# A change to a kernel

A Trainium2 kernel in raw Bass. Each change is traced through the code before it is run; then its result is given, and at the end why.

## The inputs

The reference program's inputs, by name, type and shape:

~~~text
x: float32 [128, 64, 128]
ctx_1024: float32 [128, 64, 128]
mask_BxS2_bf1: bool [128, 64]
L0_attn_W_qkv: float32 [3072, 128]
L0_attn_b_qkv: float32 [3072]
L0_attn_W_o: float32 [128, 1024]
L0_attn_b_o: float32 [128]
L0_xattn_Wq: float32 [128, 128]
L0_xattn_bq: float32 [128]
L0_xattn_Wk: float32 [128, 128]
L0_xattn_bk: float32 [128]
L0_xattn_Wv: float32 [128, 128]
L0_xattn_bv: float32 [128]
L0_xattn_Wo: float32 [128, 128]
L0_xattn_bo: float32 [128]
L0_ffn_weight: float32 [128, 128]
L0_ffn_ln_gamma: float32 [128]
L0_ffn_ln_beta: float32 [128]
L1_attn_W_basis: float32 [64, 128]
L1_attn_W_v: float32 [128, 128]
L1_attn_b_v: float32 [128]
L1_attn_W_o: float32 [128, 128]
L1_attn_b_o: float32 [128]
L1_xattn_ln_x_g: float32 [128]
L1_xattn_ln_x_b: float32 [128]
L1_xattn_ln_l_g: float32 [128]
L1_xattn_ln_l_b: float32 [128]
L1_xattn_qn_g: float32 [64]
L1_xattn_kn_g: float32 [64]
L1_xattn_Wq: float32 [128, 1024]
L1_xattn_Wkv: float32 [128, 2048]
L1_xattn_Wout: float32 [1024, 128]
L1_xattn_bout: float32 [128]
L1_ffn_Wg: float32 [8, 128]
L1_ffn_We: float32 [8, 128, 128]
L1_ffn_be: float32 [8, 128]
~~~

## The kernel

This version passes the check below. Parts that the changes do not touch are left out, as marked.

~~~python
from contextlib import ExitStack
import numpy as np
import concourse.bass as bass
from concourse import mybir
F32, F16, U32, U8 = mybir.dt.float32, mybir.dt.float16, mybir.dt.uint32, mybir.dt.uint8
ALU = mybir.AluOpType
ACT = mybir.ActivationFunctionType
AX = mybir.AxisListType
P = 128
B, S, D = 128, 64, 128
NH, DH = 16, 64
NP = NH // 2
INNER = NH * DH
TILES = 4
G = B * S // (TILES * P)
GT = TILES * P
# ... lines 17 to 19 left out
R = 64
# ... lines 21 to 39 left out
    at, out = 0, {}
# ... lines 41 to 49 left out
    def __init__(self, sem, per, lead=0):
        self.sem, self.per, self.lead = sem, per, lead
    def at(self, g, n):
        return g * self.per + (n + self.lead)
class Chain:
    def __init__(self, eng, sem):
        self.eng, self.sem, self.n = eng, sem, 0
# ... lines 57 to 63 left out
def decoder(nc, x, ctx_t, ctx, mask_t, weights_a, weights_b, weights_ab, be, consts, consts16, out):
# ... lines 65 to 68 left out
    with ExitStack() as stack:
# ... lines 70 to 75 left out
        pa = ps("pa", [P, 1024])
        pb = ps("pb", [P, 1024])
        pc = ps("pc", [P, 1024])
        pd = ps("pd", [P, 512])
        pe_ = ps("pe", [P, 512])
# ... lines 81 to 86 left out
        def w(name, a=0, b=None):
            c, buffer = ((ACOL, wts) if name in ACOL else (BCOL, wts) if name in BCOL else (ABCOL, wts_ab))
            c = c[name]
            return buffer[:, c.start + a:c.start + b if b is not None else c.stop]
# ... lines 91 to 93 left out
        ident = k("ident")
        state = sb("state", [P, G * GT])
        fstat = sb("fstat", [P, G * 2 * TILES])
        qblk = sb("qblk", [P, NP, 2, GT])
        kt = sb("kt", [P, NP, GT])
        v = sb("v", [P, 2, INNER])
        st = sb("st", [P, 2, 1024])
        zt = sb("zt", [P, NP, GT])
        pblk = sb("pblk", [P, NH, 2, S])
# ... lines 103 to 106 left out
        res = sb("res", [P, TILES, D])
# ... lines 108 to 120 left out
        def tiny(*shape):
            n = int(np.prod(shape))
            a = small[:, used[0]:used[0] + n]
            used[0] += n
            names = "abc"[:len(shape)]
            if len(shape) > 1:
                a = a.rearrange(f"p ({' '.join(names)}) -> p {' '.join(names)}", **dict(zip(names[1:], shape[1:])))
            return a
        ssq, lnv, rms = tiny(TILES), tiny(TILES), tiny(TILES)
        mx, sm, rs = tiny(2, NH), tiny(2, NH), tiny(2, NH)
        stats, mv = tiny(TILES, 6), tiny(TILES, 2)
        statsx, mvx = tiny(TILES, 6), tiny(TILES, 2)
        lnx, rstdx = tiny(TILES), tiny(TILES)
# ... lines 134 to 140 stand in the diff
        mqs = tiny(4)
        rz = tiny(NP, 2)
        rk = tiny(4, NH)
        rkl = tiny(4, NH)
        gqk = tiny(1)
        ffs = tiny(8)
        lg = tiny(TILES, E8)
        top = tiny(TILES, E8)
        topi = tiny(TILES, E8)
        selc = tiny(TILES, E8)
        selc2 = tiny(TILES, E8)
        cw = tiny(TILES, E8)
        p1, p2 = tiny(TILES), tiny(TILES)
        ix = tiny(TILES, 2)
# ... lines 155 to 161 left out
        latt, cwt, tl = kq[0:R, 0:GT], kq[0:E8, GT:2 * GT], kq[:, 2 * GT:3 * GT]
        x4 = kq[:, 3 * GT:4 * GT].rearrange("p (t c) -> p t c", c=D)
        cn = kq[:, 4 * GT:5 * GT].rearrange("p (t c) -> p t c", c=D)
        v1, z1 = kq[:, 5 * GT:6 * GT], kq[:, 6 * GT:7 * GT]
        s1, p1t = stx[:, 0:GT], stx[:, GT:2 * GT]
        x3, x5, x6 = x1, x_in, zx
        ztf = zt[:, :, :].rearrange("p a n -> p (a n)")
# ... lines 169 to 175 stand in the diff
        sqk = [pflat[:, 512 * i:512 * i + 512] for i in range(2)]
        def flat(a):
            return a[:, :, :].rearrange("p t c -> p (t c)")
        def hview(a, n=S):
            return a.rearrange("p (h n) -> p h n", n=n)
        def over(a, n):
            return a.unsqueeze(2).broadcast_to([a.shape[0], a.shape[1], n])
# ... lines 183 to 211 left out
        x3_stat, x3_rstd, x3_ready, x3_turned, x3t_ready, x3b_ready = (
            sig("x3_stat"), sig("x3_rstd"), sig("x3_ready"), sig("x3_turned"), sig("x3t_ready"), sig("x3b_ready"))
        lat_made, lat_kept, v1_made, v1_kept = sig("lat_made"), sig("lat_kept"), sig("v1_made"), sig("v1_kept")
# ... lines 215 to 220 left out
        yq_made, yq_squared, yq_sum, yq_root, yq_scaled, yq_turned, yq_a, yq_v = (
            sig("yq_made", TILES), sig("yq_squared", TILES), sig("yq_sum", TILES), sig("yq_root", TILES),
            sig("yq_scaled", TILES), sig("yq_turned", TILES), sig("yq_a", TILES), sig("yq_v", TILES))
# ... lines 224 to 227 left out
        yv_made, yv_kept, ys_made, ys_scaled, yp_ready, yl_made, yl_inv, yz_made, yz_kept, yo_made = (
# ... lines 229 to 273 left out
        def _(pe):
# ... lines 275 to 280 left out
            def pass_a(a, x):
                def context():
                    pe.wait_ge(c_loaded.sem, c_loaded.at(x, 16))
                    ctxt = flat(c_in)
                    pe.matmul(pc[:, 512:1024], w("xk"), ctxt, start=True, stop=True).then_inc(kx_made.sem, 1)
# ... lines 286 to 297 left out
                def queries_x():
                    pe.wait_ge(x1t_ready.sem, x1t_ready.at(x, 1))
                    pe.matmul(pe_[:, :], w("xq"), tx[:, :], start=True, stop=True).then_inc(qx_made.sem, 1)
# ... lines 301 to 436 left out
            def pass_b(m, n):
                def turn_xn():
                    pe.wait_ge(xn_ready.sem, xn_ready.at(n, 1))
                    if m is not None:
                        pe.wait_ge(cn_kept.sem, cn_kept.at(n, 0))
                    turn(pe_, nrm, xn_turned)
                def quantised():
                    pe.wait_ge(xq_ready.sem, xq_ready.at(n, 1))
                    pe.wait_ge(between.sem, 1)
                    for t in range(TILES):
                        last = pe.matmul(pe_[:, t * P:(t + 1) * P], tT[:, t * P:(t + 1) * P], wq[:, :],
                                         start=True, stop=True)
                    last.then_inc(f_made.sem, 1)
                def turn_x3():
                    pe.wait_ge(x3_ready.sem, x3_ready.at(n, 1))
                    turn(pe_, x3, x3_turned)
                def latents_1():
                    pe.wait_ge(x3t_ready.sem, x3t_ready.at(n, 1))
                    pe.matmul(pe_[0:R, :], w("basis"), tT[:, :], start=True, stop=True).then_inc(lat_made.sem, 1)
                def values_1():
                    pe.wait_ge(lat_kept.sem, lat_kept.at(n, 1))
                    for t in range(TILES):
                        last = pe.matmul(pe_[:, t * P:(t + 1) * P], tT[:, t * P:(t + 1) * P], w("v1"),
                                         start=True, stop=True)
                    last.then_inc(v1_made.sem, 1)
                def scores_1():
                    pe.wait_ge(v1_kept.sem, v1_kept.at(n, 1))
                    pe.matmul(pe_[:, :], ident16, causal_1, start=True, stop=False, skip_group_check=True)
                    for t in range(TILES):
                        a = slice(t * P, (t + 1) * P)
                        last = pe.matmul(pe_[:, a], latt[:, a], latt[:, a], start=False, stop=(t == TILES - 1),
                                         skip_group_check=True)
                    last.then_inc(s1_made.sem, 1)
                def turn_p1():
                    pe.wait_ge(p1_ready.sem, p1_ready.at(n, 1))
                    for t in range(TILES):
                        last = pe.transpose(pe_[:, t * P:(t + 1) * P], s1[:, t * P:(t + 1) * P], ident)
                    last.then_inc(p1_turned.sem, 1)
                def attend_1():
                    pe.wait_ge(p1t_ready.sem, p1t_ready.at(n, 1))
                    for t in range(TILES):
                        last = pe.matmul(pe_[:, t * P:(t + 1) * P], v1[:, t * P:(t + 1) * P],
                                         p1t[:, t * P:(t + 1) * P], start=True, stop=True)
                    last.then_inc(z1_made.sem, 1)
                def project_1():
                    pe.wait_ge(z1_kept.sem, z1_kept.at(n, 1))
                    for t in range(TILES):
                        last = pe.matmul(pe_[:, t * P:(t + 1) * P], z1[:, t * P:(t + 1) * P], w("o1"),
                                         start=True, stop=True)
                    last.then_inc(o1_made.sem, 1)
                def turn_ln():
                    pe.wait_ge(ln_ready.sem, ln_ready.at(n, 1))
                    turn(pe_, nrm, ln_turned)
                def turn_cn():
                    pe.wait_ge(cn_ready.sem, cn_ready.at(n, 1))
                    pe.wait_ge(ln_kept.sem, ln_kept.at(n, 1))
                    turn(pe_, cn, cn_turned)
                def queries(t):
                    dst = (pa, pc)[t % 2]
                    if t == 0:
# ... lines 497 to 530 stand in the diff
                    pe.matmul(pd[row:row + 32, :], k("sel", 32 * (u % 2), 32 * (u % 2) + 32), sqk[u % 2],
                              start=(u % 2 == 0), stop=(u % 2 == 1), skip_group_check=True).then_inc(yk_summed.sem, 1)
                def turn_sums(c):
                    pe.wait_ge(yk_sum_kept.sem, yk_sum_kept.at(m, c + 1))
                    for i in range(4):
# ... lines 536 to 542 stand in the diff
                                         w("yv", 512 * h, 512 * h + 512), start=True, stop=True)
                    last.then_inc(yv_made.sem, 1)
# ... lines 545 to 551 stand in the diff
                        last = pe.matmul(pc[:, P * p:P * p + P], kt[:, p, at:at + P],
                                         qblk[:, p, :, S * b:S * b + S], start=True, stop=True)
                    last.then_inc(ys_made.sem, 1)
                def attend_y(b):
                    pe.wait_ge(yp_ready.sem, yp_ready.at(m, b + 1))
                    pr = hview(st[:, b % 2, :])
                    if b % 4 == 0:
                        pe.wait_ge(yk_mean.sem, yk_mean.at(m, b // 4 + 1))
                    if b >= 1:
                        pe.wait_ge(yl_inv.sem, yl_inv.at(m, b))
                    for e in range(2):
                        last = pe.matmul(pd[S * e:S * e + S, :], k("ones", 0, S), pr[:, e:NH:2, :],
# ... lines 564 to 566 left out
                    if b >= 1:
                        pe.wait_ge(yz_kept.sem, yz_kept.at(m, b))
                    for p in range(NP):
                        last = pe.matmul(pb[:, P * p:P * p + P], v[:, b % 2, P * p:P * p + P],
                                         st[:, b % 2, P * p:P * p + P], start=True, stop=True)
                    last.then_inc(yz_made.sem, 1)
                def project_y(t):
                    if t == 0:
                        pe.wait_ge(yv_kept.sem, yv_kept.at(m, SEQ))
                    pe.wait_ge(yz_kept.sem, yz_kept.at(m, 2 * t + 2))
                    for p in range(NP):
                        last = pe.matmul(pa[:, t * P:t * P + P], zt[:, p, t * P:t * P + P],
# ... lines 579 to 581 left out
                def gate():
# ... lines 583 to 585 left out
                    for t in range(TILES):
                        last = pe.matmul(pc[:, E8 * t:E8 * t + E8], tx[:, t * P:(t + 1) * P], w("gate"),
                                         start=True, stop=True)
                    last.then_inc(gate_made.sem, 1)
                def experts(t):
                    dst = (pa, pb)[t % 2]
# ... lines 592 to 597 left out
                def expert_bias():
                    pe.wait_ge(cw_ready.sem, cw_ready.at(m, 1))
                    for t in range(TILES):
                        last = pe.transpose(pc[0:E8, 512 + t * P:512 + (t + 1) * P], cw[:, t, :], ident)
                    last.then_inc(cw_turned.sem, 1)
                    pe.wait_ge(cwt_ready.sem, cwt_ready.at(m, 1))
                    for t in range(TILES):
# ... lines 605 to 638 stand in the diff
                            if i == 0:
                                scores_1()
                            if i == 2:
                                turn_p1()
                            if i == 3:
# ... lines 644 to 666 left out
        def _(act):
# ... lines 668 to 670 left out
            def pass_a(a, x):
                own = Chain(act, act_own)
                def rms_root():
                    act.wait_ge(x_loaded.sem, x_loaded.at(a, 16))
                    act.wait_ge(n_turned.sem, n_turned.at(a, 0))
                    for t in range(TILES):
                        last = act.activation(nrm[:, t, :], x_in[:, t, :], ACT.Square, accum_out=ssq[:, t:t + 1])
                    own(last)
                    own(act.activation(lnv, ssq, ACT.Ln, scale=1.0 / D, bias=k("eps0")))
                    act.activation(rms, lnv, ACT.Exp, scale=-0.5).then_inc(rms_ready.sem, 1)
                def keep_q(p):
                    act.wait_ge(q_made.sem, q_made.at(a, p + 1))
                    for e in range(2):
                        r = slice(DH * e, DH * e + DH)
                        last = act.activation(qblk[r, p, e, :], pa[r, 512 * (p % 2):512 * (p % 2) + 512],
                                              ACT.Identity, bias=w("bq0", p, p + 1)[r])
                    last.then_inc(q_kept.sem, 1)
                def exps(t):
                    act.wait_ge(s_shifted.sem, s_shifted.at(a, t + 1))
                    act.activation(st[:, t % 2, :], st[:, t % 2, :], ACT.Exp).then_inc(s_exp.sem, 1)
# ... lines 691 to 698 left out
                def keep_z(t):
                    act.wait_ge(z_made.sem, z_made.at(a, t + 1))
                    act.activation(zta[t % 2].rearrange("p a n -> p (a n)"), pa[:, :],
                                   ACT.Copy).then_inc(z_kept.sem, 1)
                def keep_x1t():
                    act.wait_ge(x1_turned.sem, x1_turned.at(x, 1))
                    act.activation(tx[:, :], pe_[:, :], ACT.Copy).then_inc(x1t_ready.sem, 1)
# ... lines 706 to 711 left out
                def exps_x(t):
                    act.wait_ge(sx_shifted.sem, sx_shifted.at(x, t + 1))
                    act.activation(stx[:, :], stx[:, :], ACT.Exp).then_inc(sx_exp.sem, 1)
                def keep_px(t):
                    act.wait_ge(px_turned.sem, px_turned.at(x, t + 1))
                    act.activation(pt[t % 2][:, 0:4, :].rearrange("p a n -> p (a n)"), pb[:, 0:512],
                                   ACT.Copy).then_inc(px_a.sem, 1)
                def keep_zxt():
                    act.wait_ge(zx_turned.sem, zx_turned.at(x, 1))
                    act.activation(tx[:, :], pe_[:, :], ACT.Copy).then_inc(zxt_ready.sem, 1)
                def root(n, before, eps, log, means, dst, signal):
                    act.wait_ge(before.sem, before.at(n, 1))
                    own(act.activation(log, means[:, :, 1], ACT.Ln, bias=k(eps)))
                    act.activation(dst, log, ACT.Exp, scale=-0.5).then_inc(signal.sem, 1)
# ... lines 726 to 735 left out
                if a is not None:
                    for p in range(5, NP):
                        keep_q(p)
# ... lines 739 to 755 left out
                if x is not None:
                    root(x, r2_ready, "eps5", lnx, mvx, rstdx, rstd2)
                    root(x, stat3, "eps3", lnx, mvx, rstdf, rstd3)
# ... lines 759 to 765 left out
            def pass_b(m, n):
                own = Chain(act, act_own)
                def root(i, before, log, means, dst, signal):
                    act.wait_ge(before.sem, before.at(i, 1))
                    own(act.activation(log, means[:, :, 1], ACT.Ln, bias=k("eps5")))
                    act.activation(dst, log, ACT.Exp, scale=-0.5).then_inc(signal.sem, 1)
                def root_n(before, signal):
                    root(n, before, lnx, mvx, rstdx, signal)
                def keep(dst, src, before, signal, **affine):
                    act.wait_ge(before.sem, before.at(n, 1))
                    act.activation(dst, src, ACT.Identity if affine else ACT.Copy, **affine).then_inc(signal.sem, 1)
                def exp_1():
                    act.wait_ge(s1_shifted.sem, s1_shifted.at(n, 1))
                    act.activation(s1, s1, ACT.Exp, scale=R ** -0.5).then_inc(s1_exp.sem, 1)
                def keep_ln():
                    if m is not None:
                        act.wait_ge(yq_made.sem, yq_made.at(m, TILES))
                    keep(tl, pe_[:, :], ln_turned, ln_kept, scale=w("gl"), bias=w("bl"))
                def keep_cn():
# ... lines 785 to 803 stand in the diff
                    act.activation(st[:, 0, 0:512], pd[:, :], ACT.Copy).then_inc(yk_sum_kept.sem, 1)
                def key_root(c):
                    act.wait_ge(yk_mean.sem, yk_mean.at(m, c + 1))
                    own(act.activation(rkl, rk, ACT.Ln))
                    act.activation(rk, rkl, ACT.Exp, scale=-0.5).then_inc(yk_root.sem, 1)
                def keep_v(b):
                    act.wait_ge(yv_made.sem, yv_made.at(m, b + 1))
                    if b >= 2:
                        act.wait_ge(yz_made.sem, yz_made.at(m, b - 1))
                    act.activation(v[:, b % 2, :], pa[:, :], ACT.Copy).then_inc(yv_kept.sem, 1)
                def exps(b):
                    if b == 0:
                        act.wait_ge(x4b_ready.sem, x4b_ready.at(m, 1))
                    act.wait_ge(ys_scaled.sem, ys_scaled.at(m, b + 1))
                    act.activation(st[:, b % 2, :], st[:, b % 2, :], ACT.Exp,
                                   bias=mbl[:, b:b + 1]).then_inc(yp_ready.sem, 1)
                def inverse(b):
                    act.wait_ge(yl_made.sem, yl_made.at(m, b + 1))
                    if b >= 2:
# ... lines 823 to 857 stand in the diff
                                exp_1()
                            if i == 2:
                                keep(p1t, pe_[:, :], p1_turned, p1t_ready)
                            if i == 3:
                                keep(z1, pe_[:, :], z1_made, z1_kept, bias=w("bv1"))
# ... lines 863 to 866 left out
                        if n is not None and c == 1 and i == 1:
                            root_n(cn_stat, cn_rstd)
                        if n is not None and c == 0 and i == 4:
                            root_n(x4_stat, x4_rstd)
                if m is not None:
                    root(m, x5_stat, lnv, mv, rstd, x5_rstd)
                    act.wait_ge(gap_ready.sem, gap_ready.at(m, 1))
                    act.activation(p2, p2, ACT.Exp).then_inc(gap_exp.sem, 1)
                    act.wait_ge(cw_turned.sem, cw_turned.at(m, 1))
                    act.activation(cwt, pc[0:E8, 512:1024], ACT.Copy).then_inc(cwt_ready.sem, 1)
# ... lines 877 to 883 left out
        def _(pool):
            pool.memset(qblk[:, :, :, :], 0.0)
# ... lines 886 to 890 left out
            def pass_a(a, x):
                own = Chain(pool, pool_own)
                def residual():
                    pool.wait_ge(x_loaded.sem, x_loaded.at(a, 16))
                    pool.wait_ge(stat1.sem, stat1.at(a, 0))
                    pool.tensor_tensor(xb[:, :, :], x_in[:, :, :], tiled(w("ro0"), TILES),
                                       ALU.add).then_inc(xb_ready.sem, 1)
                def residual_x():
                    pool.wait_ge(x1_ready.sem, x1_ready.at(x, 1))
                    pool.wait_ge(r2_ready.sem, r2_ready.at(x, 0))
                    pool.tensor_tensor(xbx[:, :, :], x1[:, :, :], tiled(w("rxo"), TILES),
                                       ALU.add).then_inc(x1b_ready.sem, 1)
                def bias_vx():
                    pool.wait_ge(vx_masked.sem, vx_masked.at(x, 1))
                    pool.tensor_tensor(vdata, vdata, tiled(vbias, SEQ).rearrange("p b (i n) -> p b i n", n=16),
                                       ALU.add).then_inc(vx_ready.sem, 1)
# ... lines 907 to 911 left out
                def ffn_input():
# ... lines 913 to 918 left out
                    for t in range(TILES):
                        last = pool.tensor_scalar(y[:, t, :], x2[:, t, :], mvx[:, t, 0:1], rstdf[:, t:t + 1],
# ... lines 921 to 923 left out
                    pool.tensor_tensor(y[:, :, :], y[:, :, :], tiled(w("rfb"), TILES), ALU.add).then_inc(peak_done.sem, 1)
# ... lines 925 to 943 left out
            pool.partition_all_reduce(ffs[:, 2:3], ffs[:, 0:1], P, bass.bass_isa.ReduceOp.add).then_inc(peak_all.sem, 1)
            def pass_b(m, n):
                own = Chain(pool, pool_own)
                def residual_m():
# ... lines 948 to 952 left out
                    pool.tensor_tensor(xbx[:, :, :], x4, tiled(w("ryo"), TILES), ALU.add).then_inc(x4b_ready.sem, 1)
                def ffn_input():
                    if m is not None:
                        pool.wait_ge(x3_stat.sem, x3_stat.at(n, 0))
# ... lines 957 to 965 left out
                    pool.tensor_tensor(nrm[:, :, :], nrm[:, :, :], tiled(w("rfb"), TILES), ALU.add).then_inc(xn_ready.sem, 1)
                def residual_n():
                    pool.wait_ge(x3_ready.sem, x3_ready.at(n, 1))
                    if m is not None:
# ... lines 970 to 979 stand in the diff
                    pool.tensor_tensor(sqk[0], kt[:, p, :], kt[:, p, :], ALU.mult).then_inc(yk_squared_p.sem, 1)
                def place_latents():
                    pool.wait_ge(ln_kept.sem, ln_kept.at(n, 1))
                    if m is not None:
                        pool.wait_ge(yv_made.sem, yv_made.at(m, SEQ))
                    pool.sem_inc(pool_hold, 1)
                    pool.tensor_copy(kvt[:, :, S:2 * S], hview(tl)).then_inc(lat_placed.sem, 1)
                if n is not None:
                    ffn_input()
                if m is not None:
                    residual_m()
                if n is not None:
                    residual_n()
                if m is not None:
                    for c in range(2):
                        for p in range(0, NP, 2):
                            square(c, p)
                if n is not None:
                    place_latents()
                own.done()
            pass_b(None, 0)
            with pool.Fori(0, G - 1) as g:
                pass_b(g, g + 1)
            pass_b(G - 1, None)
        @block.vector
        def _(dve):
# ... lines 1006 to 1012 left out
            dve.tensor_scalar(maskb[0:S, :], mask8[:, :], -1.0, 1e30, ALU.add, ALU.mult).then_inc(setup.sem, 1)
            def pass_a(a, x):
# ... lines 1015 to 1022 left out
                def norm_apply(n, dst, src, means, root, before, signal):
                    dve.wait_ge(before.sem, before.at(n, 1))
                    for t in range(TILES):
                        last = dve.tensor_scalar(dst[:, t, :], src[:, t, :], means[:, t, 0:1], root[:, t:t + 1],
                                                 ALU.subtract, ALU.mult)
                    last.then_inc(signal.sem, 1)
                def normalise():
                    dve.wait_ge(rms_ready.sem, rms_ready.at(a, 1))
                    dve.tensor_tensor(nrm[:, :, :], x_in[:, :, :], over(rms, D), ALU.mult).then_inc(n_ready.sem, 1)
# ... lines 1032 to 1034 left out
                def keep_k(p):
                    dve.wait_ge(k_made.sem, k_made.at(a, p + 1))
                    dve.tensor_scalar(kt[:, p, :], pc[:, 512 * (p % 2):512 * (p % 2) + 512], w("bk0", p, p + 1), None,
                                      ALU.add).then_inc(k_kept.sem, 1)
                def keep_v(t):
                    dve.wait_ge(v_made.sem, v_made.at(a, t + 1))
                    dve.tensor_tensor(v[:, t % 2, :], pa[:, :], w("rv0"), ALU.add).then_inc(v_kept.sem, 1)
                def shift(t):
                    dve.wait_ge(s_made.sem, s_made.at(a, t + 1))
                    own(dve.tensor_reduce(mx[:, t % 2, :], hview(pc[:, :]), AX.X, ALU.max))
                    if t >= 2:
                        dve.wait_ge(p_ready.sem, p_ready.at(a, t - 1))
                    dve.tensor_tensor(hview(st[:, t % 2, :]), hview(pc[:, :]), over(mx[:, t % 2, :], S),
                                      ALU.subtract).then_inc(s_shifted.sem, 1)
                def sums(t):
# ... lines 1050 to 1053 left out
                    dve.reciprocal(rs[:, t % 2, :], sm[:, t % 2, :]).then_inc(s_norm.sem, 1)
# ... lines 1055 to 1076 left out
                def keep_px(t):
                    dve.wait_ge(px_turned.sem, px_turned.at(x, t + 1))
                    dve.tensor_copy(pt[t % 2][:, 4:8, :].rearrange("p a n -> p (a n)"),
                                    pb[:, 512:1024]).then_inc(px_v.sem, 1)
# ... lines 1081 to 1170 left out
            link(dve.tensor_scalar(wq[:, :], wq[:, :], 12582912.0, None, ALU.add))
            link(dve.tensor_scalar(wq[:, :], wq[:, :], -12582912.0, None, ALU.add))
            dve.tensor_scalar(wq[:, :], wq[:, :], 1.0, -1.0, ALU.min, ALU.max).then_inc(between.sem, 1)
            dve.wait_ge(between.sem, 1)
            def pass_b(m, n):
# ... lines 1176 to 1183 left out
                def norm_apply(i, dst, src, means, root, before, signal):
                    dve.wait_ge(before.sem, before.at(i, 1))
                    for t in range(TILES):
                        last = dve.tensor_scalar(dst[:, t, :], src[:, t, :], means[:, t, 0:1], root[:, t:t + 1],
                                                 ALU.subtract, ALU.mult)
                    last.then_inc(signal.sem, 1)
                def quantise():
                    dve.wait_ge(xn_turned.sem, xn_turned.at(n, 1))
                    own(dve.tensor_scalar(tT[:, :], pe_[:, :], ffs[:, 4:5], QB - 1e-5, ALU.mult, ALU.min))
                    dve.tensor_scalar(tT[:, :], tT[:, :], -QB + 1e-5, None, ALU.max).then_inc(xq_ready.sem, 1)
                def sum_x3():
                    dve.wait_ge(f_made.sem, f_made.at(n, 1))
                    own(dve.scalar_tensor_tensor(flat(res), pe_[:, :], ffs[:, 6:7], flat(x2), ALU.mult, ALU.add))
                    norm_stats(res, statsx, mvx, x3_stat)
                def shift_1():
                    dve.wait_ge(s1_made.sem, s1_made.at(n, 1))
                    own(dve.tensor_reduce(smx, hview(pe_[:, :], P), AX.X, ALU.max))
                    dve.tensor_tensor(hview(s1, P), hview(pe_[:, :], P), over(smx, P),
                                      ALU.subtract).then_inc(s1_shifted.sem, 1)
                def softmax_1():
                    dve.wait_ge(s1_exp.sem, s1_exp.at(n, 1))
                    own(dve.tensor_reduce(smx, hview(s1, P), AX.X, ALU.add))
                    own(dve.reciprocal(smx, smx))
                    dve.tensor_tensor(hview(s1, P), hview(s1, P), over(smx, P), ALU.mult).then_inc(p1_ready.sem, 1)
                def sum_x4():
                    dve.wait_ge(o1_made.sem, o1_made.at(n, 1))
                    dve.wait_ge(x3b_ready.sem, x3b_ready.at(n, 1))
                    own(dve.tensor_tensor(flat(res), pe_[:, :], flat(xb), ALU.add))
                    norm_stats(res, statsx, mvx, x4_stat)
                def make_x4():
                    if m is not None:
                        dve.wait_ge(x4b_ready.sem, x4b_ready.at(m, 1))
                    norm_apply(n, x4, res, mvx, rstdx, x4_rstd, x4_ready)
                    dve.wait_ge(x4_ready.sem, x4_ready.at(n, 1))
# ... lines 1218 to 1237 stand in the diff
                    dve.tensor_tensor(sqk[1], kt[:, p, :], kt[:, p, :], ALU.mult).then_inc(yk_squared_v.sem, 1)
                def key_mean(c):
                    dve.wait_ge(yk_sum_turned.sem, yk_sum_turned.at(m, c + 1))
                    dve.tensor_scalar(rk.rearrange("p b (r n) -> p b r n", n=4),
                                      pd[:, :].rearrange("p (b r n) -> p b r n", b=4, n=32)[:, :, :, 0:4],
                                      1.0 / DH, 1e-16, ALU.mult, ALU.max).then_inc(yk_mean.sem, 1)
                    dve.wait_ge(yk_root.sem, yk_root.at(m, c + 1))
                def scale_s(b):
# ... lines 1246 to 1248 left out
                    dve.tensor_tensor(hview(st[:, b % 2, :]), hview(pc[:, :]), over(rk[:, b % 4, :], S),
                                      ALU.mult).then_inc(ys_scaled.sem, 1)
                def norm_z(b):
                    dve.wait_ge(yl_inv.sem, yl_inv.at(m, b + 1))
                    dve.wait_ge(yz_made.sem, yz_made.at(m, b + 1))
                    for e in range(2):
                        r = slice(DH * e, DH * e + DH)
                        last = dve.tensor_tensor(
                            zt[r, :, S * b:S * b + S],
                            pb[r, :].rearrange("p (a e n) -> p a e n", e=2, n=S)[:, :, e, :],
                            hview(sqk[b % 2][r]), ALU.mult)
                    last.then_inc(yz_kept.sem, 1)
                def mixture():
                    dve.wait_ge(gate_made.sem, gate_made.at(m, 1))
                    own(dve.tensor_copy(lg.rearrange("p t e -> p (t e)"), pc[:, 0:TILES * E8]))
# ... lines 1264 to 1271 left out
                    own(dve.tensor_tensor(selc, tiled(k("iota"), TILES), over(ix[:, :, 0], E8), ALU.is_equal))
                    own(dve.tensor_tensor(selc2, tiled(k("iota"), TILES), over(ix[:, :, 1], E8), ALU.is_equal))
                    dve.wait_ge(gap_exp.sem, gap_exp.at(m, 1))
                    own(dve.tensor_scalar(p1, p2, 1.0, None, ALU.add))
                    own(dve.reciprocal(p1, p1))
                    own(dve.tensor_tensor(ix[:, :, 1], p2, p1, ALU.mult))
                    own(dve.tensor_tensor(selc, selc, over(p1, E8), ALU.mult))
                    own(dve.tensor_tensor(selc2, selc2, over(ix[:, :, 1], E8), ALU.mult))
                    dve.tensor_tensor(cw, selc, selc2, ALU.add).then_inc(cw_ready.sem, 1)
                    dve.wait_ge(cw_ready.sem, cw_ready.at(m, 1))
                    for t in range(TILES):
                        dve.wait_ge(e_made.sem, e_made.at(m, t + 1))
                        dve.tensor_tensor(hview(st[:, t % 2, :], D), hview((pa, pb)[t % 2][:, :], D), over(cw[:, t, :], D),
                                          ALU.mult).then_inc(e_scaled.sem, 1)
# ... lines 1286 to 1308 stand in the diff
                            norm_apply(n, nrm, x4, mvx, rstdx, ln_rstd, ln_ready)
                    if m is not None:
                        key_mean(c)
                    for i in range(5):
# ... lines 1313 to 1322 left out
                        if n is not None and c == 1 and i == 1:
                            dve.wait_ge(cb_loaded.sem, cb_loaded.at(n, 16))
                            norm_stats(c_in, statsx, mvx, cn_stat)
                        if n is not None and c == 1 and i == 2:
                            norm_apply(n, cn, c_in, mvx, rstdx, cn_rstd, cn_ready)
                if m is not None:
                    dve.wait_ge(yo_made.sem, yo_made.at(m, 1))
                    dve.wait_ge(x4b_ready.sem, x4b_ready.at(m, 1))
                    own(dve.tensor_tensor(flat(resx), pa[:, 0:512], flat(xbx), ALU.add))
                    norm_stats(resx, stats, mv, x5_stat)
                    norm_apply(m, x5, resx, mv, rstd, x5_rstd, x5_ready)
# ... lines 1334 to 1337 left out
                    own(dve.tensor_tensor(flat(resx), pd[:, :], flat(x5), ALU.add))
                    own(dve.tensor_tensor(flat(resx), flat(resx), flat(y), ALU.add))
                    norm_stats(resx, stats, mv, x6_stat)
                    dve.wait_ge(stored.sem, stored.at(m, 0))
                    norm_apply(m, x6, resx, mv, rstd, x6_rstd, x6_ready)
# ... lines 1343 to 1350 left out
def constants():
# ... lines 1352 to 1354 left out
    for e in range(2):
        sel[DH * e:DH * e + DH, e] = 1.0
        sel[DH * e:DH * e + DH, 32 + 2 + e] = 1.0
# ... lines 1358 to 1421 left out
~~~

## The check

Each version is built for the chip and then run in the instruction-level simulator with its race detector on. The run must end, and the outputs must be finite and agree with the reference within bounds. A version can fail by a data race, a semaphore race, a deadlock, NaN or inf, wrong values, a read of memory that it has not written, or a refusal by the build. The simulator fills memory that was never written with NaN and refuses most reads of bytes that still belong to an earlier tile.

## Change 1, to the kernel above

~~~diff
--- before.py
+++ after.py
@@ -134,7 +134,7 @@
         mxx, smx = tiny(NH), tiny(TILES)
         rstd, rstdf = tiny(TILES), tiny(TILES)
         fstl = tiny(8)
-        rq = tiny(NH)
+        rq = tiny(2, NH)
         mbl = tiny(SEQ)
         peaks, peak = tiny(2), tiny(2)
         bxqm = tiny(4)
@@ -169,7 +169,6 @@
         zta = [ztf[:, 1024 * i:1024 * i + 1024].rearrange("p (a n) -> p a n", n=P) for i in range(2)]
         pt = [ztf[:, 2048 + 1024 * i:3072 + 1024 * i].rearrange("p (a n) -> p a n", n=P) for i in range(2)]
         pflat = pblk[:, :, :, :].rearrange("p h a n -> p (h a n)")
-        sqt, qs = pflat[:, 0:1024], pflat[:, 1024:2048]
         kvt = vblk[:, :, :, :].rearrange("p b i n -> p (b i n)")[:, 0:SEQ * P].rearrange("p (b n) -> p b n", n=P)
         vdata = vblk[:, :, :, 0:16]
         vbias = fold[:, 0:D]
@@ -497,34 +496,32 @@
                         pe.wait_ge(ln_kept.sem, ln_kept.at(m, 1))
                         pe.wait_ge(e_scaled.sem, e_scaled.at(m, 0))
                     if t >= 2:
-                        pe.wait_ge(yq_scaled.sem, yq_scaled.at(m, t - 1))
+                        pe.wait_ge(yq_a.sem, yq_a.at(m, t - 1))
+                        pe.wait_ge(yq_v.sem, yq_v.at(m, t - 1))
                     for c in range(2):
                         last = pe.matmul(dst[:, 512 * c:512 * c + 512], tl[:, t * P:(t + 1) * P],
                                          w("yq", 512 * c, 512 * c + 512), start=True, stop=True)
                     last.then_inc(yq_made.sem, 1)
                 def turn_q(t):
                     pe.wait_ge(yq_scaled.sem, yq_scaled.at(m, t + 1))
-                    if t >= 1:
-                        pe.wait_ge(yq_a.sem, yq_a.at(m, t))
-                        pe.wait_ge(yq_v.sem, yq_v.at(m, t))
                     for p in range(NP):
-                        last = pe.transpose(pb[:, P * p:P * p + P], qs[:, P * p:P * p + P], ident)
+                        last = pe.transpose((pa, pc)[t % 2][:, P * p:P * p + P], st[:, t % 2, P * p:P * p + P], ident)
                     last.then_inc(yq_turned.sem, 1)
                 def keys(c, p):
                     if p == 0 and c == 0:
-                        pe.wait_ge(yq_a.sem, yq_a.at(m, TILES))
-                        pe.wait_ge(yq_v.sem, yq_v.at(m, TILES))
                         pe.wait_ge(lat_placed.sem, lat_placed.at(m, 1))
                         pe.wait_ge(cn_kept.sem, cn_kept.at(m, 1))
                     if p == 0 and c == 1:
-                        pe.wait_ge(yz_kept.sem, yz_kept.at(m, 4))
+                        pe.wait_ge(ys_scaled.sem, ys_scaled.at(m, 4))
                     if p >= 2:
                         pe.wait_ge(yk_kept.sem, yk_kept.at(m, NP * c + p - 1))
-                    pe.matmul(pb[:, 512 * (p % 2):512 * (p % 2) + 512], w("yk", P * p, P * p + P),
+                    pe.matmul((pb, pc)[c][:, 512 * (p % 2):512 * (p % 2) + 512], w("yk", P * p, P * p + P),
                               kvt[:, 4 * c:4 * c + 4, :], start=True, stop=True).then_inc(yk_made.sem, 1)
                 def key_sums(c, u):
                     if c == 0 and u == 0:
                         pe.wait_ge(x6_stat.sem, x6_stat.at(m, 0))
+                    if c == 1 and u == 0:
+                        pe.wait_ge(yl_inv.sem, yl_inv.at(m, 4))
                     squared = (yk_squared_p, yk_squared_v)[u % 2]
                     pe.wait_ge(squared.sem, squared.at(m, NP // 2 * c + u // 2 + 1))
                     row = 32 * (u // 2)
@@ -536,7 +533,10 @@
                         last = pe.transpose(pd[:, P * i:P * i + P], st[:, 0, P * i:P * i + P], ident)
                     last.then_inc(yk_sum_turned.sem, 1)
                 def values_y(b):
-                    if b >= 1:
+                    if b == 0:
+                        pe.wait_ge(yq_a.sem, yq_a.at(m, TILES - 1))
+                        pe.wait_ge(yq_v.sem, yq_v.at(m, TILES - 1))
+                    else:
                         pe.wait_ge(yv_kept.sem, yv_kept.at(m, b))
                     for h in range(2):
                         last = pe.matmul(pa[:, 512 * h:512 * h + 512], kvt[:, b, :],
@@ -545,7 +545,10 @@
                 def scores_y(b):
                     if b % 4 == 0:
                         pe.wait_ge(yk_kept.sem, yk_kept.at(m, NP * (b // 4) + NP))
-                    if b >= 1:
+                    if b == 0:
+                        pe.wait_ge(yq_a.sem, yq_a.at(m, TILES))
+                        pe.wait_ge(yq_v.sem, yq_v.at(m, TILES))
+                    else:
                         pe.wait_ge(ys_scaled.sem, ys_scaled.at(m, b))
                     at = P * (b % 4)
                     for p in range(NP):
@@ -605,34 +608,47 @@
                         last = pe.matmul(pd[:, t * P:(t + 1) * P], cwt[:, t * P:(t + 1) * P], be_sb[:, :],
                                          start=True, stop=True)
                     last.then_inc(be_made.sem, 1)
-                for t in range(TILES + 1):
-                    if m is not None and t < TILES:
-                        queries(t)
-                    if m is not None and t >= 1:
-                        turn_q(t - 1)
-                    if n is not None and t == 1:
-                        turn_xn()
-                    if n is not None and t == 2:
-                        quantised()
+                if m is not None:
+                    queries(0)
+                    queries(1)
                 for c in range(2):
                     for p in range(NP + 2):
                         if m is not None and p < NP:
                             keys(c, p)
                         if m is not None and p >= 2:
                             key_sums(c, p - 2)
-                        if n is not None and c == 0 and p == 3:
-                            turn_x3()
-                        if n is not None and c == 0 and p == 6:
-                            latents_1()
-                    if n is not None:
-                        if c == 0:
-                            values_1()
-                        else:
+                        if m is not None and c == 0:
+                            if p == 1:
+                                turn_q(0)
+                            if p == 3:
+                                turn_q(1)
+                                queries(2)
+                            if p == 5:
+                                queries(3)
+                            if p == 6:
+                                turn_q(2)
+                            if p == 8:
+                                turn_q(3)
+                        if m is not None and p == 8:
+                            values_y(4 * c)
+                        if n is not None and c == 0:
+                            if p == 1:
+                                turn_xn()
+                            if p == 4:
+                                quantised()
+                            if p == 7:
+                                turn_x3()
+                            if p == 9:
+                                latents_1()
+                        if n is not None and c == 1 and p == 8:
                             turn_ln()
                     if m is not None:
                         turn_sums(c)
+                        scores_y(4 * c)
+                    if n is not None and c == 0:
+                        values_1()
                     for i in range(5):
-                        if m is not None and i < 4:
+                        if m is not None and 1 <= i < 4:
                             values_y(4 * c + i)
                             scores_y(4 * c + i)
                         if n is not None and c == 0:
@@ -785,19 +801,20 @@
                     if m is not None:
                         act.wait_ge(yv_made.sem, yv_made.at(m, SEQ))
                     keep(kvt[:, :, 0:S], hview(pe_[:, :]), cn_turned, cn_kept, scale=w("gx"), bias=w("bx"))
+                def query_square(t):
+                    act.wait_ge(yq_made.sem, yq_made.at(m, t + 1))
+                    act.activation(v[:, t % 2, :], (pa, pc)[t % 2][:, :], ACT.Square).then_inc(yq_squared.sem, 1)
                 def query_root(t):
-                    act.wait_ge(yq_made.sem, yq_made.at(m, t + 1))
-                    act.activation(sqt, (pa, pc)[t % 2][:, :], ACT.Square).then_inc(yq_squared.sem, 1)
                     act.wait_ge(yq_sum.sem, yq_sum.at(m, t + 1))
-                    own(act.activation(rq, mx[:, t % 2, :], ACT.Ln))
-                    act.activation(rq, rq, ACT.Exp, scale=-0.5).then_inc(yq_root.sem, 1)
+                    own(act.activation(rq[:, t % 2, :], mx[:, t % 2, :], ACT.Ln))
+                    act.activation(rq[:, t % 2, :], rq[:, t % 2, :], ACT.Exp, scale=-0.5).then_inc(yq_root.sem, 1)
                 def keep_q(t):
                     act.wait_ge(yq_turned.sem, yq_turned.at(m, t + 1))
-                    act.activation(qblk[0:DH, :, 0, t * P:(t + 1) * P], hview(pb[0:DH, :], P), ACT.Copy,
+                    act.activation(qblk[0:DH, :, 0, t * P:(t + 1) * P], hview((pa, pc)[t % 2][0:DH, :], P), ACT.Copy,
                                    scale=gqk[0:DH]).then_inc(yq_a.sem, 1)
                 def keep_k(c, p):
                     act.wait_ge(yk_made.sem, yk_made.at(m, NP * c + p + 1))
-                    act.activation(kt[:, p, :], pb[:, 512 * (p % 2):512 * (p % 2) + 512],
+                    act.activation(kt[:, p, :], (pb, pc)[c][:, 512 * (p % 2):512 * (p % 2) + 512],
                                    ACT.Copy).then_inc(yk_kept.sem, 1)
                 def keep_sums(c):
                     act.wait_ge(yk_summed.sem, yk_summed.at(m, NP * c + NP))
@@ -823,35 +840,54 @@
                         act.wait_ge(yz_kept.sem, yz_kept.at(m, b - 1))
                     own(act.activation(sqk[b % 2], pd[:, :], ACT.Ln))
                     act.activation(sqk[b % 2], sqk[b % 2], ACT.Exp, scale=-1.0).then_inc(yl_inv.sem, 1)
-                for t in range(TILES + 1):
-                    if m is not None and t < TILES:
-                        query_root(t)
-                    if m is not None and t >= 1:
-                        keep_q(t - 1)
-                    if n is not None and t == 2:
-                        root_n(x3_stat, x3_rstd)
+                if m is not None:
+                    query_square(0)
+                    query_square(1)
+                    query_root(0)
+                    query_root(1)
                 for c in range(2):
-                    for p in range(NP):
-                        if m is not None:
+                    for p in range(NP + 1):
+                        if m is not None and p < NP:
                             keep_k(c, p)
-                        if n is not None and c == 0 and p == 3:
+                        if m is not None and c == 0:
+                            if p == 1:
+                                keep_q(0)
+                            if p == 3:
+                                keep_q(1)
+                                query_square(2)
+                            if p == 4:
+                                query_root(2)
+                            if p == 5:
+                                query_square(3)
+                        if n is not None and c == 0 and p == 5:
+                            root_n(x3_stat, x3_rstd)
+                        if m is not None and c == 0:
+                            if p == 5:
+                                query_root(3)
+                            if p == 6:
+                                keep_q(2)
+                            if p == 8:
+                                keep_q(3)
+                        if n is not None and c == 0 and p == 7:
                             keep(tT[:, :], pe_[:, :], x3_turned, x3t_ready)
-                        if n is not None and c == 0 and p == 6:
-                            keep(latt, pe_[0:R, :], lat_made, lat_kept)
                         if n is not None and c == 1 and p == 3:
                             root_n(ln_stat, ln_rstd)
                     if m is not None:
-                        keep_sums(c)
+                        keep_v(4 * c)
                     if n is not None:
                         if c == 0:
-                            keep(v1, pe_[:, :], v1_made, v1_kept)
+                            keep(latt, pe_[0:R, :], lat_made, lat_kept)
                         else:
                             keep_ln()
                     if m is not None:
+                        keep_sums(c)
                         key_root(c)
+                    if n is not None and c == 0:
+                        keep(v1, pe_[:, :], v1_made, v1_kept)
                     for i in range(5):
+                        if m is not None and 1 <= i < 4:
+                            keep_v(4 * c + i)
                         if m is not None and i < 4:
-                            keep_v(4 * c + i)
                             exps(4 * c + i)
                         if n is not None and c == 0:
                             if i == 0:
@@ -970,10 +1006,8 @@
                         pool.wait_ge(x4_stat.sem, x4_stat.at(n, 0))
                     pool.tensor_tensor(xb[:, :, :], x3[:, :, :], tiled(w("ro1"), TILES), ALU.add).then_inc(x3b_ready.sem, 1)
                 def square(c, p):
-                    if p == 0 and c == 0:
-                        pool.wait_ge(yq_turned.sem, yq_turned.at(m, TILES))
                     if p == 0 and c == 1:
-                        pool.wait_ge(yz_kept.sem, yz_kept.at(m, 4))
+                        pool.wait_ge(yz_kept.sem, yz_kept.at(m, 3))
                     if p >= 2:
                         pool.wait_ge(yk_summed.sem, yk_summed.at(m, NP * c + p - 1))
                     pool.wait_ge(yk_kept.sem, yk_kept.at(m, NP * c + p + 1))
@@ -1218,20 +1252,20 @@
                     norm_stats(x4, statsx, mvx, ln_stat)
                 def query_sum(t):
                     dve.wait_ge(yq_squared.sem, yq_squared.at(m, t + 1))
-                    own(dve.tensor_reduce(sm[:, t % 2, :], hview(sqt), AX.X, ALU.add))
+                    own(dve.tensor_reduce(sm[:, t % 2, :], hview(v[:, t % 2, :]), AX.X, ALU.add))
                     dve.tensor_scalar(mx[:, t % 2, :], sm[:, t % 2, :], 1.0 / DH, 1e-16, ALU.mult,
                                       ALU.max).then_inc(yq_sum.sem, 1)
                 def keep_q(t):
                     dve.wait_ge(yq_turned.sem, yq_turned.at(m, t + 1))
-                    dve.tensor_scalar(qblk[DH:P, :, 1, t * P:(t + 1) * P], hview(pb[DH:P, :], P), gqk[DH:P],
+                    dve.tensor_scalar(qblk[DH:P, :, 1, t * P:(t + 1) * P], hview((pa, pc)[t % 2][DH:P, :], P), gqk[DH:P],
                                       None, ALU.mult).then_inc(yq_v.sem, 1)
                 def scale_q(t):
                     dve.wait_ge(yq_root.sem, yq_root.at(m, t + 1))
-                    dve.tensor_tensor(hview(qs), hview((pa, pc)[t % 2][:, :]), over(rq, DH),
+                    dve.tensor_tensor(hview(st[:, t % 2, :]), hview((pa, pc)[t % 2][:, :]), over(rq[:, t % 2, :], DH),
                                       ALU.mult).then_inc(yq_scaled.sem, 1)
                 def square(c, p):
-                    if p == 1 and c == 0:
-                        dve.wait_ge(yq_turned.sem, yq_turned.at(m, TILES))
+                    if p == 1 and c == 1:
+                        dve.wait_ge(yz_kept.sem, yz_kept.at(m, 4))
                     if p >= 2:
                         dve.wait_ge(yk_summed.sem, yk_summed.at(m, NP * c + p - 1))
                     dve.wait_ge(yk_kept.sem, yk_kept.at(m, NP * c + p + 1))
@@ -1286,23 +1320,35 @@
                         dve.wait_ge(e_scaled.sem, e_scaled.at(m, t + 1))
                         own(dve.tensor_reduce(y[:, t, :], st[:, t % 2, :].rearrange("p (e n) -> p n e", e=E8), AX.X,
                                               ALU.add))
-                for t in range(TILES + 1):
-                    if m is not None and t < TILES:
-                        query_sum(t)
-                    if m is not None and t >= 1:
-                        keep_q(t - 1)
-                    if m is not None and t < TILES:
-                        scale_q(t)
-                    if n is not None and t == 1:
-                        quantise()
-                    if n is not None and t == 2:
-                        sum_x3()
-                    if n is not None and t == 3:
-                        norm_apply(n, x3, res, mvx, rstdx, x3_rstd, x3_ready)
+                if m is not None:
+                    query_sum(0)
+                    query_sum(1)
+                    scale_q(0)
+                    scale_q(1)
                 for c in range(2):
                     for p in range(1, NP, 2):
+                        if m is not None and c == 0 and p == 5:
+                            scale_q(2)
                         if m is not None:
                             square(c, p)
+                        if n is not None and c == 0 and p == 1:
+                            quantise()
+                        if n is not None and c == 0 and p == 5:
+                            sum_x3()
+                        if m is not None and c == 0:
+                            if p == 1:
+                                keep_q(0)
+                            if p == 3:
+                                keep_q(1)
+                                query_sum(2)
+                            if p == 5:
+                                query_sum(3)
+                                keep_q(2)
+                                scale_q(3)
+                        if n is not None and c == 0 and p == 5:
+                            norm_apply(n, x3, res, mvx, rstdx, x3_rstd, x3_ready)
+                        if m is not None and c == 0 and p == 7:
+                            keep_q(3)
                         if n is not None and c == 1 and p == 1:
                             make_x4()
                         if n is not None and c == 1 and p == 5:
~~~

### Trace

1. Hunks in order.
 - `rq` grows from `tiny(NH)` to `tiny(2, NH)`; `sqt` and `qs` (views of `pflat`) go.
 - PE `queries` waits `yq_a`/`yq_v` instead of `yq_scaled`; `turn_q` reads `st[:, t % 2]` and writes `pa`/`pc` instead of `pb`.
 - `keys` uses `pb` for c=0 and `pc` for c=1; `key_sums(1, 0)` gains a `yl_inv` wait; `values_y(0)` and `scores_y(0)` gain `yq_a`/`yq_v` waits.
 - The PE schedule interleaves query turns, `turn_xn`, `quantised` and `turn_x3` with the key loop.
 - ACT: `query_square` split out into `v`; `rq` per parity; `keep_q` and `keep_k` read the new banks; schedule interleaved.
 - Pool `square`: the `yq_turned` wait goes, and `yz_kept` 4 becomes 3.
 - DVE: `query_sum` reads `v`, `scale_q` writes `st`, `square(1, 1)` waits `yz_kept` 4; `quantise`, `sum_x3` and the x3 `norm_apply` move into the key loop.

2. `rq` adds 16 elements to `small`; growth is small, and the size of `small` is left out. The new operands are SBUF for ACT and DVE, PSUM for PE output, and Pool still touches only `kt` and `sqk`. Legal.

3. Is `v` overwritten while `query_sum` still reads it? `query_square(2)` writes `v[:, 0]`. ACT has by then passed `query_root(0)`, which waits `yq_sum` 1, signalled after the reduce of `v[:, 0]`. `query_square(3)` has `yq_sum` 2 from `query_root(1)`. `keep_v(0)` follows `query_root(2)`, and `keep_v(1)` follows `query_root(3)`. Closed.

4. Does `scale_q(2)` overwrite `st[:, 0]` under `turn_q(0)`? It waits `yq_root` 3, which traces back through `yq_sum` 3, `yq_squared` 3 and `yq_made` 3 to `queries(2)`, which waits `yq_a` 1, itself after `yq_turned` 1. Closed. `keep_sums(0)` writes `st[:, 0, 0:512]` after ACT `keep_q(2)` waited `yq_turned` 3.

5. PSUM. `turn_q(0)` overwrites `pa` after `yq_scaled` 1, which follows both readers (Square and `scale_q`). `queries(2)` waits `yq_a` 1 and `yq_v` 1. `values_y(0)` on `pa` waits count 3, the last use of `pa` by `turn_q(2)`; `scores_y(0)` on `pc` waits count 4. For c=1, `keys(1, 0)` on `pc` waits `ys_scaled` 4, so `scale_s(3)` has read it. The two `keep_q` halves share banks but sit in partitions 0-63 and 64-127; the Trainium skill's PSUM page says different quadrants of a bank do not collide. Closed.

6. `sqk`. Pool `square(1, 0)` writes `sqk[0]`, last read by `norm_z(2)`, hence `yz_kept` 3. DVE `square(1, 1)` writes `sqk[1]`, last read by `norm_z(3)`, hence `yz_kept` 4. For `pd`, `key_sums(1, 0)` waits `yl_inv` 4, after `inverse(3)` read it. Counts agree.

7. Progress, prologue `pass_b(None, 0)`. With m None only the n-work remains. PE runs `turn_xn`, `quantised`, `turn_x3`; DVE runs `quantise`, `sum_x3`, the x3 `norm_apply`; ACT runs `root_n(x3_stat, x3_rstd)` between them. Pool runs `ffn_input`, `residual_n`, `place_latents`. No `square` exists, so `x3_ready` reaches 1 and the visible order moves.

8. Progress, first loop trip `pass_b(0, 1)`, PE, ACT and DVE only.
 - PE: `queries(0)`, `queries(1)`, `keys(0, 0)`, `keys(0, 1)`, `turn_q(0)`, `turn_xn`, `keys(0, 2)`, `key_sums(0, 0)`.
 - ACT: squares and roots 0 and 1, `keep_k(0, 0)`, `keep_k(0, 1)`, `keep_q(0)`, `keep_k(0, 2)`, `keep_k(0, 3)`.
 - DVE: `query_sum` 0 and 1, `scale_q` 0 and 1, `square(0, 1)`, `quantise`, `keep_q(0)`, `square(0, 3)`, `keep_q(1)`, `query_sum(2)`, `scale_q(2)`, `square(0, 5)`, `sum_x3`, `query_sum(3)`, `keep_q(2)`, `scale_q(3)`, x3 `norm_apply`.
 Among these three, the later chain is consistent if Pool supplies its squares: `queries(3)` needs `yq_a` and `yq_v` 2, `root_n(x3_stat)` needs `sum_x3`, and `query_root(3)` needs `query_sum(3)` after it; each producer stands earlier.

9. Does Pool supply its squares? `key_sums(0, 0)` waits `squared.at(m, NP // 2 * c + u // 2 + 1)` on `yk_squared_p`, that is count 1, from Pool `square(0, 0)`. The Pool order is not in the diff: `ffn_input()`, `residual_m()`, `residual_n()`, and only then `for c in range(2): for p in range(0, NP, 2): square(c, p)`.
 `residual_n` begins with `pool.wait_ge(x3_ready.sem, x3_ready.at(n, 1))`. `x3_ready` is declared `sig("x3_ready")` with no count; for n=1 it needs the second increment, and the prologue gave one.

10. Who gives the second? Only DVE `norm_apply(n, x3, res, mvx, rstdx, x3_rstd, x3_ready)`, now at c == 0, p == 5, behind `square(0, 3)` and `square(0, 5)`.
 DVE `square(0, 3)` waits `yk_summed.at(m, NP * c + p - 1)`, count 2, so `key_sums(0, 0)` and `key_sums(0, 1)` must both be done. `key_sums(0, 0)` needs Pool `square(0, 0)`.
 The circle: Pool at `residual_n` waits for x3; DVE at `square(0, 3)` waits for PE; PE at `key_sums(0, 0)` waits for Pool.

11. Could another path break it? Pool's sequencer runs its stream in order, so a blocked `wait_ge` keeps `square(0, 0)` from being issued. The other lines inside `residual_n` can only come after its first wait. Before the change, `norm_apply` ran at t == 3 of the query loop, ahead of every DVE `square` and every `key_sums`, so Pool's early `residual_n` was satisfiable. The removed Pool `yq_turned` wait does not help, since it stood after `residual_n`.
 PE also cannot reach `quantised` at p == 4, so `f_made` and `sum_x3` are out of reach as well.

12. Weighing. The buffer moves into `v`, `st`, `pa` and `pc` are covered by their waits. The moved x3 work is not covered by Pool's unmoved order: the three-engine cycle is met in the first trip with both m and n, on every schedule, before any output is complete. No possible race stands ahead of it. The forecast is a deadlock at `pass_b(0, 1)`.

Verdict before the run: it deadlocks (chance of passing: 3 in 100).

### Result

The version deadlocked.

~~~text
DeadlockException: Deadlock detected!
simulate(): machine quiescent with 11 timeline(s) still parked — deadlock:
  Core 0: PE waits for PL, PL waits for DVE, DVE waits for PE.
  The program has branches, so an instruction said to be still to come may never run.
  Core 0: PE is stuck at I-1079 (Matmult, kernel.py:528): yk_squared_p (Sem206) is 0 and must be >= 1. PL I-2921 (TensorTensor, kernel.py:1014) would add 1, but comes 3 instructions after I-2914, where PL is stuck; 15 more instructions would add to it.
  Core 0: PL is stuck at I-2914 (EventSemaphore, just before kernel.py:1007): x3_ready (Sem170) is 1 and must be >= 2. DVE I-3599 (TensorScalarPtr, kernel.py:1221) would add 1, but comes 26 instructions after I-3555, where DVE is stuck.
  Core 0: DVE is stuck at I-3555 (RegisterAlu, just before kernel.py:1272): yk_summed (Sem208) is 0 and must be >= 2. PE I-1079 (Matmult, kernel.py:528) would add 1, but PE is stuck at it; 31 more instructions would add to it.
  Core 0: ACT is stuck at I-2316 (Activation, kernel.py:817): yk_made (Sem204) is 3 and must be >= 4. PE I-1048 (Matmult, kernel.py:518) adds 1 on each pass of its loop, and PE is stuck in that loop at I-1079; 31 more instructions would add to it.
  Core 0: SP is stuck at I-4104 (FusedRegOps, just before
~~~

## Trying a fix

Steps 9 and 10 found it: PE lacks yk_squared_p 1, Pool's residual_n lacks x3_ready 2, and DVE's square(0, 3) lacks yk_summed 2. Repair: run residual_n after Pool's c=0 squares, which feed the moved x3 work, yet before square(1, 0), since sum_x4 needs x3b_ready.

~~~diff
--- before.py
+++ after.py
@@ -1023,5 +1023,5 @@
                 if m is not None:
                     residual_m()
-                if n is not None:
+                if m is None:
                     residual_n()
                 if m is not None:
@@ -1029,4 +1029,6 @@
                         for p in range(0, NP, 2):
                             square(c, p)
+                        if n is not None and c == 0:
+                            residual_n()
                 if n is not None:
                     place_latents()
~~~

The four Pool squares of c=0 need only yk_kept up to 7 and yk_summed up to 5, neither of which needs x3b_ready. PE can then reach quantised, and turn_q(2) for keep_q(2), so x3_ready arrives. Prologue and epilogue keep one and no residual_n. The remaining risk is a race or a stall in the rescheduled PE, ACT and DVE streams, which the deadlock hid; the recounted waits look closed. Chance of passing: 82 in 100.

The patched version passed the check.

The run confirms that moving `residual_n()` behind Pool's c == 0 squares ends the deadlock and that no second fault shows in the simulator; the patched version was not run on a chip. The patch cures the fault and keeps every hunk. By the printed waits, a call after `square(0, 4)` would also do, since nothing before the x3 `norm_apply` needs `square(0, 6)`; that was not run.

## Why change 1 failed

The deciding rule comes from the code: each engine's stream runs in order, so work that a wait depends on must not stand behind that wait, on its own engine or round a circle of engines.

Before the change these lines were protected by DVE's order: the x3 `norm_apply` ran at t == 3 of the query loop, before any DVE square, and needed none of Pool's squares.

A chip would hang too (not run): the Trainium skill's page on debugging hangs names unsatisfiable semaphore waits as a cause.

The trace in hindsight. Steps 9 and 10 decided it, and they hold. Step 8's order also fits the place where ACT is stuck, which is `keep_k(0, 3)`.

Step 2 is false in "Pool still touches only `kt` and `sqk`": that holds for `square`, but `place_latents` copies `tl` into `kvt` and `residual_n` reads `x3` and writes `xb`. "The new operands are SBUF for ACT and DVE" is false too: both `keep_q` halves now read `pa` or `pc`, and ACT `keep_k` reads `pc` for c == 1, all in PSUM, which both engines may read. Nothing rests on either.

Steps 3 to 6 recount correctly. The deadlock itself does not test them, though the patched version, with the same lines, passes. Step 2 left the size of `small` open; the patched version, which keeps `rq` at `tiny(2, NH)`, was built and passed.

To carry over. When a producer moves later on one engine, behind waits that depend on a second engine, check every other engine's wait for it: work that those waits need must not stand behind that wait in an in-order stream, here Pool's squares behind `residual_n`.
